# A change to a kernel

A Trainium2 kernel in raw Bass. Each change is traced through the code before it is run; then its result is given, and at the end why.

## The inputs

From the reference program:

~~~python
kernel_name = 'mk_gnn_ffn_d1_gnn_r8_b8a4d5'
~~~

The reference program's inputs, by name, type and shape:

~~~text
x: float32 [1250, 768]
src: int32 [41250]
dst: int32 [41250]
L0_gnn_W1: float32 [768, 768]
L0_gnn_att_src1: float32 [768]
L0_gnn_att_dst1: float32 [768]
L0_gnn_b1: float32 [768]
L0_gnn_W2: float32 [768, 768]
L0_gnn_att_src2: float32 [768]
L0_gnn_att_dst2: float32 [768]
L0_gnn_b2: float32 [768]
L0_ffn_Wqkv: float32 [768, 2304]
L0_ffn_Wproj: float32 [768, 768]
L0_ffn_Wrouter: float32 [768, 8]
L0_ffn_W1: float32 [8, 768, 384]
L0_ffn_W2: float32 [8, 384, 768]
L0_ffn_ln1_g: float32 [768]
L0_ffn_ln1_b: float32 [768]
L0_ffn_ln2_g: float32 [768]
L0_ffn_ln2_b: float32 [768]
~~~

## The kernel

This version passes the check below. Parts that the changes do not touch are left out, as marked.

~~~python
import math
import numpy as np
import concourse.bass as bass
from concourse import mybir
from contextlib import ExitStack
N = 1250
P = 125
T = N // P
D = 768
KD = D // 128
HALF = D // 2
EDGES = 41250
H = 12
HD = D // H
NE = 8
FF = 384
# ... lines 17 to 21 left out
GQ = 250
# ... lines 23 to 26 left out
BANK = 512
S = 128
TILES = (2 * N + NE * (S - 1)) // S
ROW = D + NE
# ... lines 31 to 104 left out
        self.eng, self.sem, self.base, self.turn, self.n = eng, sem, 0, 0, 0
    def did(self, ins):
        ins.then_inc(self.sem, 1)
        self.n += 1
    def wait(self):
        self.eng.wait_ge(self.sem, self.turn + (self.base + self.n))
    def loop(self, i, per):
        self.base, self.n, self.turn, self.per = self.base + self.n, 0, i * per, per
    def end(self, turns):
        assert self.n == self.per, (self.n, self.per)
        self.base, self.n, self.turn = self.base + turns * self.per, 0, 0
def build(nc, x, src, dst, gw1, gas1, gad1, gb1, gw2, gas2, gad2, gb2,
# ... lines 117 to 130 left out
    def put(name, shape, dt, at=None):
        n = int(np.prod(shape[1:])) * size[dt]
        n = (n + 31) // 32 * 32
        if at is None:
            at = top[0]
            top[0] += n
        put.end = at + n
        assert base + put.end <= nc.sbuf_usable_end, (name, put.end)
        return nc.alloc_sbuf_tensor_at(name, shape, dt, offset=base + at)
    ident = put("ident", [128, 128], f32)
# ... lines 141 to 148 left out
    MROW = top[0]
# ... lines 150 to 152 left out
    mrow = put("mrow", [T, P], f32r, at=MROW)
    assert put.end <= top[0]
    mcol = put("mcol", [P, 2, T], f32)
# ... lines 156 to 226 left out
    digit = put("digit", [128, 3, NCOLS], f32, at=put.end)
# ... lines 228 to 237 stand in the diff
    XT = FREE
    xthi = put("xthi", [128, KD, N], f32r, at=XT)
    xtlo = put("xtlo", [128, KD, N], f32r, at=put.end)
    VAT = put.end
    val = put("val", [P, H // 2, T, 128], f32, at=VAT)
# ... lines 243 to 245 left out
    q2 = put("q2", [128, 2, N], f32r, at=put.end)
# ... lines 247 to 251 left out
    wqst = put("wqst", [128, 2, KD, 128], f32, at=put.end)
# ... lines 253 to 262 stand in the diff
    oxlo = put("oxlo", [128, 2, D - 18], f32r, at=put.end)
# ... lines 264 to 266 left out
    wrst = put("wrst", [128, KD, NE], f32, at=put.end)
# ... lines 268 to 273 stand in the diff
    ythi = put("ythi", [128, KD, P], f32r, at=put.end)
    ytlo = put("ytlo", [128, KD, P], f32r, at=put.end)
    RINGS_END = put.end
    xg = put("xg", [S, 2, ROW], f32, at=RINGS)
# ... lines 278 to 292 left out
    both = put("both", [P, T, NE], f32, at=put.end)
# ... lines 294 to 310 left out
    index = put("index", [S, 2, TILES], i32, at=put.end)
    later = put("later", [S, 2, TILES], f32, at=put.end)
# ... lines 313 to 320 stand in the diff
    eslot = put("eslot", [S, TILES], i32, at=put.end)
    reach = put("reach", [S, TILES, NE + 1], f32, at=put.end)
    w1hi = put("w1hi", [128, 2, KD, FF], f32r, at=XT)
    w1lo = put("w1lo", [128, 2, KD, FF], f32r, at=put.end)
# ... lines 325 to 339 left out
    with ctx:
        ps = ctx.enter_context(nc.psum_tensor("ps", [128, 8 * BANK], f32))
        sems = {}
        def sem(name):
            if name not in sems:
                sems[name] = ctx.enter_context(nc.semaphore(name))
            return sems[name]
        def bank(b, rows=128, cols=BANK):
            return ps[0:rows, b * BANK:b * BANK + cols]
# ... lines 349 to 367 left out
        def alone(eng):
            eng.sem_inc(sem("passed"), 1)
# ... lines 370 to 379 left out
        def load_split_sp(sp, n, dram, stage, chunks):
            for k in chunks:
                if k >= 2:
                    sp.wait_ge(sem("w_lo"), KD * n + k - 1)
                sp.dma_start(stage[:, k % 2, :], dram[k * 128:(k + 1) * 128, :]).then_inc(sem(f"w_in{k % 2}"), 16)
        def split_act(act, n, stage, hi, chunks=range(KD)):
            for k in chunks:
                act.wait_ge(sem(f"w_in{k % 2}"), 16 * (KD // 2 * n + k // 2 + 1))
                act.activation(hi[:, k, :], stage[:, k % 2, :], ACT.Copy).then_inc(sem("w_hi"), 1)
        def split_pool(pool, n, stage, hi, lo, chunks=range(KD)):
            for k in chunks:
                pool.wait_ge(sem("w_hi"), KD * n + k + 1)
# ... lines 392 to 408 left out
            last.then_inc(sem("tile_raw"), 1)
# ... lines 410 to 415 left out
                pe.wait_ge(sem("tile_yfree"), T + t + 1)
# ... lines 417 to 422 left out
            last.then_inc(sem("tile_y"), 1)
# ... lines 424 to 439 left out
            act.wait_ge(sem("tile_raw"), T + t + 3)
            act.wait_ge(sem("tile_y"), T + t + 1)
            act.activation(halves(txhi2[:, t % 2, :]), two(0, 128, 3 * P), ACT.Relu).then_inc(sem("tile_hi"), 1)
        def result2(act, t):
            act.wait_ge(sem("tile_y"), T + t + 3)
# ... lines 445 to 491 left out
                .then_inc(sem("tile_yfree"), 1)
# ... lines 493 to 518 left out
            dve.wait_ge(sem("w_hi"), KD + k + 1)
# ... lines 520 to 565 left out
        def v_turn(pe, t):
# ... lines 567 to 574 left out
            last.then_inc(sem("tile_raw"), 1)
        def v_half(pe, t, h):
            u = t % 2
            if t == h == 0:
                pe.wait_ge(sem("w_lo"), 3 * KD)
            if h == 0:
                pe.wait_ge(sem("tile_lo"), 2 * T + t + 3)
                if t < 2:
                    pe.wait_ge(sem("agg_read"), 2 * T + t + 1)
                else:
# ... lines 585 to 591 stand in the diff
            act.wait_ge(sem("tile_raw"), 2 * T + t + 3)
            act.activation(xthi[:, :, t * P:(t + 1) * P].rearrange("p (a k) c -> p a k c", a=2),
                           two(t % 2 * 2, 128, 3 * P).rearrange("p a (k c) -> p a k c", k=3), ACT.Copy).then_inc(sem("tile_hi"), 1)
        def v_out(act, t):
            act.wait_ge(sem("tile_y"), 2 * T + t + 3)
            act.activation(val[:, :, t, :].rearrange("p (a r) c -> p a r c", a=2),
                           two(4 + 2 * (t % 2), P, HALF).rearrange("p a (r c) -> p a r c", c=128), ACT.Copy)\
                .then_inc(sem("tile_yfree"), 1)
        def v_lower(dve, t):
            dve.wait_ge(sem("tile_hi"), 2 * T + t + 1)
            dve.tensor_tensor(xtlo[:, :, t * P:(t + 1) * P].rearrange("p (a k) c -> p a k c", a=2),
                              two(t % 2 * 2, 128, 3 * P).rearrange("p a (k c) -> p a k c", k=3),
                              xthi[:, :, t * P:(t + 1) * P].rearrange("p (a k) c -> p a k c", a=2).bitcast(f32),
                              ALU.subtract).then_inc(sem("tile_lo"), 1)
# ... lines 606 to 624 left out
        def source_row1(act, n):
# ... lines 626 to 628 left out
            act.activation(srow[0:k, 0:rows], ps[0:k, SPARE:SPARE + rows], ACT.Copy).then_inc(sem("agg_esb"), 1)
# ... lines 630 to 639 left out
        def product_score1(dve, k):
            if k == 0:
                dve.wait_ge(sem("att_in"), 32)
            dve.wait_ge(sem("w_hi"), k + 1)
# ... lines 644 to 683 left out
            pe.wait_ge(sem("tile_yfree"), T * (n + 1) + 1)
            sums(0, 0, range(T - 1))
            pe.wait_ge(sem("tile_yfree"), T * (n + 1) + 2)
# ... lines 687 to 734 left out
        def leaky(dve, n, t):
            dve.wait_ge(sem("agg_raw"), t + (T * n + 1))
            if n == 0 and t == 1:
                dve.wait_ge(sem("tile_y"), T + 2)
# ... lines 739 to 759 left out
        def agg_dve(dve, order, n, before, finish, after):
            def maximum(t):
                far_max(dve, order, n, t)
                shift_sum(dve, order, n, t)
                shift(dve, order, n, t)
            def step(k):
# ... lines 766 to 783 left out
            maximum(2)
# ... lines 785 to 793 stand in the diff
        NUM_AT = ((8, 13, 18, 22), (9, 13, 18, 22))
# ... lines 795 to 800 stand in the diff
        def by_pool(j):
# ... lines 802 to 808 left out
        def attention_pe(pe):
            pe.sem_inc(sem("pv"), PV0)
            def project(p, between=None, ahead=None):
                pe.wait_ge(sem("wq_lo"), p + 2)
                if not isinstance(p, int):
                    pe.wait_ge(sem("m_set"), 3 * p)
                for m in range(2):
                    for c, (at, n) in enumerate(CHUNKS):
                        if m:
# ... lines 818 to 826 left out
            def rough(p, e, t):
                if t == 0:
                    pe.wait_ge(sem("q_lo"), 2 * p + e + 1)
# ... lines 830 to 841 stand in the diff
                last.then_inc(sem("rough"), 1)
# ... lines 843 to 858 stand in the diff
                    o = ps[0:P, (3 + b) * BANK + z * GQ:(3 + b) * BANK + (z + 1) * GQ]
                    pe.matmul(o, kst[:, e, kt * P:(kt + 1) * P], qst[:, e, g * GQ:(g + 1) * GQ],
                              start=True, stop=False)
                    last = pe.matmul(o, k2[:, e, kt * P:(kt + 1) * P], q2[:, e, g * GQ:(g + 1) * GQ],
                                     start=False, stop=True)
                last.then_inc(sem("st"), 1)
            def weighted(p, e, j):
# ... lines 866 to 868 left out
                if kp == 0:
                    pe.wait_ge(sem("o_row"), 2 * NG * p + (NG * e + g + 1))
                    if not (isinstance(p, int) and p == H // 2 - 1 and NG * e + g >= NG + 2):
                        pe.wait_ge(sem("o_part"), 2 * NG * p + (NG * e + g + 1))
                if j == 0:
                    pe.wait_ge(sem("v_set"), 2 * p + e + 1)
                b = (6 + (NG * e + g) % 2) * BANK
# ... lines 876 to 887 stand in the diff
                for j in range(LAG):
                    scores(p, e, j)
# ... lines 890 to 897 stand in the diff
                    scores(p, e, j)
                    aside(j - 0.5)
                    weighted(p, e, j - LAG)
                    aside(j)
# ... lines 902 to 904 left out
            def pair(p, last):
                head(p, 0, (p, 1))
                if not last:
                    tail(p, 0, (UNITS - 3, UNITS - 2))
                    project(p + 1, lambda: tail(p, 0, (UNITS - 1,)), lambda: start(p, 1))
                    head(p, 1, (p + 1, 0))
                    start(p + 1, 0, lambda j: weighted(p, 1, UNITS - LAG + j))
                else:
                    start(p, 1, lambda j: weighted(p, 0, UNITS - LAG + j))
                    head(p, 1, None)
                    tail(p, 1)
            for i in range(T - 2):
                v_turn(pe, i + 1)
                v_half(pe, i // 2, i % 2)
            v_turn(pe, T - 1)
            v_half(pe, T // 2 - 1, 0)
            pe.wait_ge(sem("tile_lo"), 3 * T + 2)
            project(0)
# ... lines 923 to 934 stand in the diff
        def attention_act(act):
            def split_qk(p):
                act.wait_ge(sem("wq_in"), 32 * p + 32)
                if not isinstance(p, int) or p > 0:
                    act.wait_ge(sem("qk_raw"), 6 * p)
                act.activation(wqhi[:, :, :, :].rearrange("p m k c -> p (m k c)"),
                               wqst[:, :, :, :].rearrange("p m k c -> p (m k c)"), ACT.Copy).then_inc(sem("wq_hi"), 1)
            def set_raw(p, chunks=range(6)):
                if (not isinstance(p, int) or p > 0) and chunks[0] == 0:
                    act.wait_ge(sem("qk_split"), 2 * p)
                for j in chunks:
# ... lines 946 to 948 left out
                    act.activation(raw[:, m, at:at + n], bank(c, 128, n), ACT.Copy).then_inc(sem("raw_set"), 1)
            def set_k(p, e):
                r = 64 * e
                act.wait_ge(sem("raw_set"), 6 * p + 6)
                act.wait_ge(sem("q_hi"), 2 * p + e + 1)
                act.activation(kst[64 - r:128 - r, e, :], raw[r:r + 64, 1, :], ACT.Copy).then_inc(sem("kst_set"), 1)
            def set_q(p, e):
                r = 64 * e
                act.activation(q2[r:r + 64, e, :], qst[r:r + 64, e, :].bitcast(f32), ACT.Copy).then_inc(sem("q2_set"), 1)
            def set_m(p, e, i):
                r = 64 * (1 - e)
                act.wait_ge(sem("m_raw"), 3 * p + (2 * e + i + 1))
                if i == 0:
# ... lines 962 to 971 stand in the diff
                    act.wait_ge(sem("v_set"), 2 * p + 2)
                b = (6 + (NG * e + g) % 2) * BANK
                act.activation(outt[64 * e:64 * e + HD, ds(p, 1), g * GQ:(g + 1) * GQ].rearrange("c o q -> c (o q)"),
                               ps[0:HD, b:b + GQ], ACT.Copy).then_inc(sem("o_part"), 1)
            def exps(p, e, between):
                for j in range(UNITS):
# ... lines 978 to 980 left out
                    act.activation(prhi[:, n % RING, :], bank(3 + n % 3, P, 2 * GQ), ACT.Exp, scale=float(HD) ** -0.5)
                    wait_lo(act, p, e, j - place(e, j)[1])
                    act.activation(prob[:, n % 3, :], bank(3 + n % 3, P, 2 * GQ), ACT.Exp, scale=float(HD) ** -0.5)\
                        .then_inc(sem("exp"), 1)
# ... lines 985 to 994 stand in the diff
                else:
                    for k in range(KD):
                        (steps, more)[k // 3][5 * (k % 3) + 9] = lambda k=k: split_act(act, 3, wpst, wphi, (k,))
                for g, j in enumerate(NUM_AT[0]):
                    steps[j] = lambda g=g: numerators(p, 0, g)
                if not isinstance(p, int) or p > 0:
                    steps[4] = lambda: numerators(p - 1, 1, NG - 1)
                exps(p, 0, steps)
                if not last:
                    for g, j in enumerate(NUM_AT[1]):
                        more[j] = lambda g=g: numerators(p, 1, g)
                    set_raw(p + 1, (0,))
                    numerators(p, 0, NG - 1)
                    set_raw(p + 1, range(1, 5))
                else:
                    more[4] = lambda: numerators(p, 0, NG - 1)
                    for t in range(2):
                        more[O_HI_AT[t]] = lambda t=t: o_hi(act, t)
                exps(p, 1, more)
            act.sem_inc(sem("exp"), 3)
            act.sem_inc(sem("o_part"), 2)
            for t in range(T // 2 - 1):
# ... lines 1017 to 1019 left out
                v_out(act, t)
                if t == 2:
                    split_qk(0)
            set_raw(0)
# ... lines 1024 to 1034 stand in the diff
            pair(H // 2 - 1, True)
        def lower_part(eng, p, e, j, done):
# ... lines 1037 to 1047 left out
        def attention_dve(dve, order):
            dve.sem_inc(sem("o_row"), 2)
            dve.sem_inc(sem("pr_lo"), 3)
            dve.wait_ge(sem("set_pool"), HEADS_CLEAR)
            def split(p, e, step):
                r = 64 * e
                if step == 0:
                    dve.wait_ge(sem("raw_set"), 6 * p + 3)
                    if not isinstance(p, int) or p > 0:
                        dve.wait_ge(sem("st"), PAIR * p + (UNITS * e - UNITS))
                    dve.tensor_copy(qst[r:r + 64, e, :], raw[r:r + 64, 0, :]).then_inc(sem("q_hi"), 1)
                elif step == 1:
                    dve.wait_ge(sem("raw_set"), 6 * p + 6)
                    dve.tensor_copy(kst[r:r + 64, e, :], raw[r:r + 64, 1, :]).then_inc(sem("k_hi"), 1)
                elif step == 2:
                    dve.wait_ge(sem("q_hi"), 2 * p + e + 1)
                    dve.tensor_tensor(qst[64 - r:128 - r, e, :], raw[r:r + 64, 0, :], qst[r:r + 64, e, :].bitcast(f32),
                                      ALU.subtract).then_inc(sem("q_lo"), 1)
                else:
                    dve.wait_ge(sem("k_hi"), 2 * p + e + 1)
                    dve.tensor_tensor(k2[r:r + 64, e, :], raw[r:r + 64, 1, :], kst[r:r + 64, e, :].bitcast(f32),
                                      ALU.subtract).then_inc(sem("qk_split"), 1)
            def maximum(p, e, t):
                dve.wait_ge(sem("rough"), 20 * p + (10 * e + t + 1))
                dve.tensor_reduce(mcol[:, e, t:t + 1], ps[0:P, 0:N], AX.X, ALU.max, negate=True).then_inc(sem("max"), 1)
            def pv_done(p, e, g):
                dve.wait_ge(sem("pv"), PAIR * p + (UNITS * e + 5 * g + 5 + PV0))
                if e == g == 0:
                    dve.wait_ge(sem("v_set"), 2 * p + 2)
# ... lines 1077 to 1079 left out
            def outputs(p, e, g):
                b = pv_done(p, e, g)
                dve.tensor_copy(zt[64 * e:64 * e + HD, g * GQ:(g + 1) * GQ], ps[HD:2 * HD, b:b + GQ]).then_inc(sem("o_row"), 1)
            def last_outputs(p, g):
# ... lines 1084 to 1088 left out
                dve.tensor_tensor(heads(p, 1, g), ps[0:HD, b:b + GQ], z, ALU.mult).then_inc(sem("o_row"), 1)
# ... lines 1090 to 1093 left out
            def quotients(p, g, both):
                order.wait()
                dve.wait_ge(sem("o_part"), 2 * NG * p + (g + 3))
                dve.tensor_tensor(heads(p, 0, g), heads(p, 0, g), zt[0:HD, g * GQ:(g + 1) * GQ], ALU.mult)
                if both:
                    last = dve.tensor_tensor(heads(p - 1, 1, g), heads(p - 1, 1, g), zt[HD:2 * HD, g * GQ:(g + 1) * GQ], ALU.mult)
                if isinstance(p, int) and p == H // 2 - 1 and g >= len(LAST_AT):
                    last.then_inc(sem("late_rows"), 1)
# ... lines 1102 to 1109 stand in the diff
                        ending(OUT_AT[e].index(j))
                    if j in steps:
                        steps[j]()
            def turn(p, both):
                steps = {LOWER_QK_AT[m]: lambda m=m: lower_qk(dve, p + 1, m) for m in range(2)}
                steps[LOWER_K2_AT] = lambda: split(p, 1, 3)
                head(p, 0, (p, 1), steps, lambda g: outputs(p, 0, g))
                for g in range(NG):
                    if g == 2:
                        outputs(p, 0, NG - 1)
                    inverse(p, g, both)
                    quotients(p, g, both)
                split(p + 1, 0, 0)
                split(p + 1, 0, 2)
                head(p, 1, (p + 1, 0), {SPLIT_AT: lambda: split(p + 1, 0, 1), SPLIT_AT + 1: lambda: split(p + 1, 0, 3)},
                     lambda g: outputs(p, 1, g))
                for step in (0, 2, 1):
                    split(p + 1, 1, step)
                outputs(p, 1, NG - 1)
            def last_turn(p):
                head(p, 0, (p, 1), {LOWER_K2_AT: lambda: split(p, 1, 3)}, lambda g: outputs(p, 0, g))
                outputs(p, 0, NG - 1)
                steps = {j: lambda g=g: inverse(p, g, True) for g, j in enumerate(LAST_AT)}
                steps.update({j + 2: lambda g=g: quotients(p, g, True) for g, j in enumerate(LAST_AT)})
                steps.update({j: lambda t=t: o_lo(dve, t) for t, j in enumerate(O_LO_AT)})
                head(p, 1, None, steps, lambda g: last_outputs(p, g))
                last_outputs(p, NG - 1)
                for g in range(len(LAST_AT), NG):
                    inverse(p, g, True)
                    quotients(p, g, True)
# ... lines 1140 to 1148 stand in the diff
                turn(i + 1, True)
            order.end(H // 2 - 2)
            last_turn(H // 2 - 1)
        def o_hi(act, t):
            if t >= 2:
                act.wait_ge(sem("o_y"), t - 1)
            act.wait_ge(sem("o_row"), NG * (H - 1) + (t // 2 + 3))
# ... lines 1156 to 1165 left out
        def o_pe(pe):
            def product(t):
                u = t % 2
                if t == 0:
                    pe.wait_ge(sem("exp"), PAIR * H // 2 + 3)
                if t == 1:
                    pe.wait_ge(sem("o_row"), NG * H + 2)
                pe.wait_ge(sem("o_lo"), t + 1)
                if t >= 2:
                    pe.wait_ge(sem("o_read"), t - 1)
# ... lines 1176 to 1183 left out
            def turn(t):
                if t == T - 1:
                    pe.wait_ge(sem("n2_row"), T)
                else:
                    pe.wait_ge(sem("n2_row"), t + 1)
                if t >= 1:
                    pe.wait_ge(sem("rows_lo"), t)
                for k in range(KD):
                    if t == T - 1 and k == KD // 2:
                        last.then_inc(sem("tile_raw"), 1)
                        pe.wait_ge(sem("n2_row"), T + 1)
                    at = k // 3 * BANK + k % 3 * P
                    last = pe.transpose(ps[:, at:at + P], xnr[:, t % 2, k * 128:(k + 1) * 128], ident[0:P, 0:P])
                last.then_inc(sem("rows_raw"), 1)
# ... lines 1198 to 1218 left out
            pe.wait_ge(sem("o_read"), T - 1)
# ... lines 1220 to 1238 left out
        def experts_pe(pe):
            def turn(j):
                pe.wait_ge(sem(f"g_in{j % 4}"), 16 * (j // 4 + 1))
                pe.wait_ge(sem("rows_lo"), T + j)
                for k in range(KD):
                    at = k // 3 * BANK + k % 3 * S
                    last = pe.transpose(ps[:, at:at + S], rows(j)[:, k * 128:(k + 1) * 128], ident[:, :])
                last.then_inc(sem("rows_raw"), 1)
# ... lines 1247 to 1293 left out
        def _(sp):
# ... lines 1295 to 1324 left out
            def weights2(k):
                if k < 2:
                    sp.wait_ge(sem("tile_y"), T + 2)
# ... lines 1328 to 1330 left out
                sp.dma_start(wst[:, k % 2, :], gw2[k * 128:(k + 1) * 128, :]).then_inc(sem(f"w_in{k % 2}"), 16)
# ... lines 1332 to 1335 left out
            def row_in(t):
# ... lines 1337 to 1341 left out
                else:
                    sp.wait_ge(sem("tile_raw"), T + t + 1)
# ... lines 1344 to 1365 left out
            sp.wait_ge(sem("tile_y"), 2 * T + 2)
# ... lines 1367 to 1377 left out
            def v_in(t):
                if t >= 3:
                    sp.wait_ge(sem("tile_raw"), 2 * T + t)
# ... lines 1381 to 1383 left out
            def load_qk(p):
                sp.wait_ge(sem("wq_lo"), p + 1)
                for m in range(2):
                    sp.dma_start(wqst[:, m, :, :], wqkv.rearrange("(k r) c -> r k c", r=128)[:, :, ds(m * D + p * 128, 128)])\
                        .then_inc(sem("wq_in"), 16)
# ... lines 1389 to 1395 stand in the diff
            for t in range(T - 2):
# ... lines 1397 to 1408 left out
            def m_row(p, e):
                r = 64 * (1 - e)
                tiles = TURNED_M[1 - e][0]
                sp.wait_ge(sem("m_set"), 3 * p + (2 * e + 1))
                sp.dma_start(q2[r:r + 1, e, 0:tiles * P].bitcast(f32).rearrange("o (t c) -> o t c", t=tiles),
                             mrow[0:tiles, :].bitcast(f32)).then_inc(sem("m_in"), 16)
# ... lines 1415 to 1425 left out
            sp.wait_ge(sem("qk_raw"), 6 * (H // 2))
# ... lines 1427 to 1433 left out
            sp.dma_start(row2[:, 0, :], bcast(ln2g)).then_inc(sem("lnrow_in"), 16)
            sp.wait_ge(sem("w_lo"), 4 * KD)
# ... lines 1436 to 1451 stand in the diff
            sp.dma_start(xg_d.rearrange("(t p) c -> p t c", p=P)[:, :, D:ROW], gate[:, :, :]).then_inc(sem("gates_out"), 16)
# ... lines 1453 to 1464 left out
        def _(pool):
# ... lines 1466 to 1470 left out
            pool.sem_inc(sem("set_pool"), 1)
# ... lines 1472 to 1477 left out
            pool.sem_inc(sem("set_pool"), 1)
            order.did(pool.iota(iota[:, :], [[1, COUNTS_IN_ROW]], base=0, channel_multiplier=0, allow_small_or_imprecise_dtypes=True))
            order.wait()
            pool.sem_inc(sem("set_pool"), 1)
# ... lines 1482 to 1490 left out
            pool.sem_inc(sem("set_pool"), 1)
# ... lines 1492 to 1500 left out
            pool.sem_inc(sem("set_pool"), 1)
            pool.sem_inc(sem("wq_lo"), 1)
            def set_v(p, e, part):
                values = val[:, ds(p, 1), :, HD * e:HD * (e + 1)].rearrange("p o t c -> p (o t) c")
# ... lines 1505 to 1515 stand in the diff
                    if by_pool(j):
                        lower_part(pool, p, e, j, "pr_lo_pool")
                    if j in steps:
                        steps[j]()
            pool.sem_inc(sem("pr_lo_pool"), 3)
            pool.wait_ge(sem("agg_sum"), 2 * T + 2)
            order.did(pool.memset(q2[:, :, :].bitcast(f32), 0.0))
# ... lines 1523 to 1525 left out
            order.did(pool.memset(k2[64:65, 0, :].bitcast(f32), 1.0))
# ... lines 1527 to 1541 stand in the diff
            head(H // 2 - 1, 0, steps)
            head(H // 2 - 1, 1, more)
# ... lines 1544 to 1563 left out
            pool.sem_inc(sem("route_consts"), 1)
            for t in range(T):
                u = t % 2
                pool.wait_ge(sem("o_read"), t + 1)
# ... lines 1568 to 1591 left out
            pool.sem_inc(sem("marked"), 1)
# ... lines 1593 to 1607 left out
        def _(pe):
            pe.sem_inc(sem("tile_raw"), 2)
            pe.sem_inc(sem("tile_y"), 2)
# ... lines 1611 to 1626 left out
                last.then_inc(sem("tile_raw"), 1)
# ... lines 1628 to 1632 left out
                            pe.wait_ge(sem("w_hi"), k + 1)
# ... lines 1634 to 1642 left out
                    last.then_inc(sem("tile_y"), 1)
# ... lines 1644 to 1647 left out
                    pe.wait_ge(sem("tile_yfree"), t + 1)
# ... lines 1649 to 1654 left out
                    last.then_inc(sem("tile_y"), 1)
# ... lines 1656 to 1672 left out
            def tile_all(j):
                pe.wait_ge(sem("cnt_read"), j + 1)
                for h in range(DIGITS):
# ... lines 1676 to 1678 left out
                    def turn(r, first, last):
                        for u in range(8):
                            pe.wait_ge(sem("ohg_ready"), r * 8 + (ALL_STEPS * c + u + 1))
                            pe.matmul(bank(3, P, PACK), ohdg[:, u % 4, :], ohsg[:, u % 4, :],
                                      start=first and u == 0, stop=last and u == 7).then_inc(sem("ohg_free"), 1)
# ... lines 1684 to 1709 left out
                                    pe.wait_ge(sem("tile_yfree"), T + 1 + (i > 0))
# ... lines 1711 to 1733 left out
        def _(act):
# ... lines 1735 to 1753 left out
                act.wait_ge(sem("tile_raw"), t + 1)
# ... lines 1755 to 1759 left out
                act.wait_ge(sem("tile_raw"), t + 3)
                if t in SOURCES_AT:
                    source_row1(act, SOURCES_AT.index(t))
                act.wait_ge(sem("tile_y"), t + 1)
                act.activation(halves(txhi[:, t % 2, :]), two(0, 128, 3 * P), ACT.Copy).then_inc(sem("tile_hi"), 1)
            def result1(t):
                act.wait_ge(sem("tile_y"), t + 3)
# ... lines 1767 to 1781 left out
                act.activation(whi2[:, k, :], wst[:, k % 2, :], ACT.Copy).then_inc(sem("w_hi"), 1)
# ... lines 1783 to 1790 left out
                act.activation(whi[:, k, :], wall[:, k, :], ACT.Copy).then_inc(sem("w_hi"), 1)
# ... lines 1792 to 1874 left out
            def ahead(k):
                if k == 2:
# ... lines 1877 to 1883 stand in the diff
                    v_higher(act, 1)
# ... lines 1885 to 1888 left out
            def last_hi():
                act.wait_ge(sem("logit_raw"), T - 1)
                act.wait_ge(sem("tile_raw"), 3 * T + 3)
# ... lines 1892 to 1906 left out
            act.activation(wrhl[:, :, 0:NE], wrst[:, :, :], ACT.Copy).then_inc(sem("route_act"), 1)
# ... lines 1908 to 1916 left out
            def split_w1(j):
# ... lines 1918 to 1920 left out
                act.activation(w1hi[:, j % 2, :, :].rearrange("p k c -> p (k c)"),
                               w1all[:, ds(e, 1), :, :].rearrange("p o k c -> p (o k c)"), ACT.Copy).then_inc(sem("w1_hi"), 1)
# ... lines 1923 to 1937 left out
            def gelu(j):
# ... lines 1939 to 1941 left out
                act.activation(gel[:, :], bank(2, S, FF), ACT.Gelu).then_inc(sem("gelu"), 1)
# ... lines 1943 to 1955 left out
            act.wait_ge(sem("w1_in"), 16 * NE)
# ... lines 1957 to 1982 left out
        def _(dve):
            order = Order(dve, sem("dve_order"))
            dve.sem_inc(sem("tile_lo"), 2)
            dve.sem_inc(sem("tile_yfree"), 2)
# ... lines 1987 to 2018 left out
                dve.wait_ge(sem("w_hi"), k + 1)
# ... lines 2020 to 2037 left out
                    .then_inc(sem("tile_yfree"), 1)
# ... lines 2039 to 2047 left out
                dve.wait_ge(sem("w_hi"), KD + k + 1)
# ... lines 2049 to 2069 left out
            def tile_all(j):
                for h in range(DIGITS):
                    c = DIGITS * j + h
                    nodes = iota[:, :].rearrange("p (c four) -> p c four", four=DIGITS)[:, :, h]
                    def turn(r, first):
                        for u in range(8):
                            dve.wait_ge(sem("ohg_free"), r * 8 + (ALL_STEPS * c + u + 5))
                            if first and u == 0:
                                s_col = d_col = selfc[:, j:j + 1]
                            else:
                                q = r * 8 + (u - 1)
                                s_col, d_col = edge[:, 0, ds(q, 1)], edge[:, 1, ds(q, 1)]
                            dve.tensor_scalar(ohdg[:, u % 4, :], iota[:, j * P:(j + 1) * P], d_col, None, ALU.is_equal)
                            dve.tensor_scalar(ohsg[:, u % 4, :], nodes, s_col, None, ALU.is_equal).then_inc(sem("ohg_ready"), 1)
# ... lines 2084 to 2203 left out
            dve.tensor_scalar(flag[0:1, 0:1], ps[0:1, 2 * BANK:2 * BANK + 1], 0.0, None, ALU.is_gt).then_inc(sem("start_dve"), 1)
# ... lines 2205 to 2216 left out
            with dve.Else():
                order.n = at_branch
                dve.memset(ps[0:P, 2 * BANK:4 * BANK], 0.0).then_inc(sem("cleared"), 1)
# ... lines 2220 to 2244 left out
            def finish2(t, u):
# ... lines 2246 to 2248 left out
                dve.sem_inc(sem("agg_read"), 1)
                dve.sem_inc(sem("x1_row"), 1)
# ... lines 2251 to 2261 left out
                    dve.wait_ge(sem(f"xres_in{u}"), 32 * ((k - 2) // 2 + 1))
                    order.did(dve.tensor_tensor(xres[:, u, :], xres[:, u, :], brow[:, :], ALU.add))
# ... lines 2264 to 2270 stand in the diff
                if k in (T, T + 1):
# ... lines 2272 to 2283 left out
            def residual(t):
# ... lines 2285 to 2292 left out
                dve.sem_inc(sem("o_read"), 1)
                moments(row, u, 0, "c")
            def last_residual():
# ... lines 2296 to 2305 left out
                dve.sem_inc(sem("o_read"), 1)
# ... lines 2307 to 2316 left out
            def last_lo():
                dve.wait_ge(sem("tile_hi"), 3 * T + 1)
                dve.tensor_tensor(ytlo[:, 0:3, :], bank(0, 128, 3 * P).rearrange("p (k c) -> p k c", k=3),
                                  ythi[:, 0:3, :].bitcast(f32), ALU.subtract).then_inc(sem("tile_lo"), 1)
                dve.wait_ge(sem("rows_hi"), T)
                dve.tensor_tensor(ytlo[:, 3:KD, :], bank(1, 128, 3 * P).rearrange("p (k c) -> p k c", k=3),
                                  ythi[:, 3:KD, :].bitcast(f32), ALU.subtract).then_inc(sem("rows_lo"), 1)
            def top(t):
# ... lines 2325 to 2329 left out
                dve.sem_inc(sem("logit_read"), 1)
# ... lines 2331 to 2390 left out
            tiles, cum, first, limit = (ecol[:, c, :] for c in range(4))
# ... lines 2392 to 2531 left out
~~~

## The check

Each version is built for the chip and then run in the instruction-level simulator with its race detector on. The run must end, and the outputs must be finite and agree with the reference within bounds. A version can fail by a data race, a semaphore race, a deadlock, NaN or inf, wrong values, a read of memory that it has not written, or a refusal by the build. The simulator fills memory that was never written with NaN and refuses most reads of bytes that still belong to an earlier tile. The race detector takes semaphore waits and drains, with what follows from them, as order. Queue order serves between TensorE's matmuls and transposes, except in the row-tile case below; on another engine it does not order a compute instruction's write after an earlier compute instruction's read, whatever the distance. It also counts as data races, when nothing orders them, two engines on one PSUM bank and 32-partition quadrant, reads included; two matmuls from different row tiles of one tiling mode into one bank and quadrant; and two Pool instructions in which different Q7 cores both read or both write the same 16 partitions, the cores being counted from each operand's start partition. A wait on an engine's compute instruction covers its earlier compute instructions. Most reads of SBUF or PSUM bytes last written under another tensor's name are refused, padding included.

## Change 1, to the kernel above

~~~diff
--- before.py
+++ after.py
@@ -228,10 +228,10 @@
     xres = put("xres", [P, 2, D], f32, at=W2AT)
     xab = put("xab", [P, D], f32, at=put.end)
     xnb = put("xnb", [P, D], f32, at=put.end)
-    wvhi = put("wvhi", [128, KD, D], f32r, at=put.end)
     WVAT = put.end
-    wvst = put("wvst", [128, KD, D], f32, at=WVAT)
-    wvlo = put("wvlo", [128, KD, D], f32r, at=WVAT)
+    wv = put("wv", [128, 2, 2, KD, HALF], f32r, at=WVAT)
+    wvs = put("wvs", [128, 2, 2, KD, HALF], f32, at=WVAT)
+    VTIN = put.end
     vtin = put("vtin", [P, 3, D], f32, at=put.end)
     lnrow = put("lnrow", [P, 2, D], f32, at=ATT)
     GRAPH_TOP = top[0]
@@ -253,10 +253,13 @@
     prob = put("prob", [P, 3, 2 * GQ], f32, at=put.end)
     prhi = put("prhi", [P, RING, 2 * GQ], f32r, at=put.end)
     prlo = put("prlo", [P, RING, 2 * GQ], f32r, at=put.end)
-    vhi = put("vhi", [P, 2, T, 128], f32r, at=put.end)
-    vlo = put("vlo", [P, 2, T, HD], f32r, at=put.end)
+    vhi1 = put("vhi1", [P, T, 128], f32r, at=put.end)
+    vlo1 = put("vlo1", [P, T, HD], f32r, at=put.end)
     zt = put("zt", [128, N], f32, at=put.end)
-    ATT_END = put.end
+    assert put.end <= VTIN
+    vhi0 = put("vhi0", [P, T, 128], f32r, at=VTIN)
+    vlo0 = put("vlo0", [P, T, HD], f32r, at=put.end)
+    vhi, vlo = (vhi0, vhi1), (vlo0, vlo1)
     wphi = put("wphi", [128, KD, D], f32r, at=XT)
     wplo = put("wplo", [128, KD, D], f32r, at=put.end)
     oxhi = put("oxhi", [128, 2, D - 18], f32r, at=put.end)
@@ -268,6 +271,7 @@
     wrhl = put("wrhl", [128, KD, 2 * NE], f32r, at=put.end)
     assert put.end <= VAT
     w1all = put("w1all", [128, NE, KD, FF], f32, at=HEADS)
+    xain1 = put("xain1", [P, D], f32, at=put.end - 4 * KD * FF)
     RINGS = put.end
     accr = put("accr", [P, 2, D], f32, at=RINGS)
     xnr = put("xnr", [P, 2, D], f32, at=put.end)
@@ -313,8 +317,7 @@
     twice = put("twice", [P, T], f32, at=put.end)
     marked = put("marked", [P, 2, T], f32, at=put.end)
     mark16 = put("mark16", [P, 2 * T], f16, at=put.end)
-    xain1 = put("xain1", [P, D], f32, at=max(ATT_END, put.end))
-    xg3 = put("xg3", [S, ROW], f32, at=put.end - 4 * D)
+    xg3 = put("xg3", [S, ROW], f32, at=put.end)
     gslot = put("gslot", [S, TILES], f32, at=put.end)
     gjunk = put("gjunk", [S, 2, NE], f32, at=put.end)
     upto = put("upto", [S, NE], i32, at=put.end)
@@ -585,7 +588,7 @@
                     pe.wait_ge(sem("tile_yfree"), 2 * T + t + 1)
             for k in range(KD):
                 last = three(pe, bank(4 + 2 * u + h, P, HALF), xthi[:, k, t * P:(t + 1) * P], xtlo[:, k, t * P:(t + 1) * P],
-                             wvhi[:, k, h * HALF:(h + 1) * HALF], wvlo[:, k, h * HALF:(h + 1) * HALF], k == 0, k == KD - 1)
+                             wv[:, h, 0, k, :], wv[:, h, 1, k, :], k == 0, k == KD - 1)
             if h == 1:
                 last.then_inc(sem("tile_y"), 1)
         def v_higher(act, t):
@@ -785,9 +788,11 @@
             for k in range(T + 3):
                 step(k)
             dve.wait_ge(sem("agg_w"), T * (n + 1))
+        MAXIMA = 2 * BANK + 256
         PV0 = UNITS + RING
         PAIR = 2 * UNITS
         ROUGH_AT = ((3, 5, 7, 9, 11, 13, 15, 17, 19, 21), (6, 8, 9.5, 11, 12.5, 14, 15.5, 17, 20, 21.5))
+        FIRST_ROUGH_AT = (2.5,) + ROUGH_AT[0][1:]
         OUT_AT = ((9, 13, 19, 23), (8, 14, 19, 23))
         MAXIMA_AT = ((23,), (18.5, 23))
         TURNED_M = ((T,), (8, T))
@@ -795,6 +800,10 @@
         O_HI_AT, O_LO_AT = (18, 21), (20, 24)
         LAST_AT = (1, 5, 10)
         SPLIT_AT, SET_K_AT, SET_Q_AT, SPLIT_QK_AT, LOWER_QK_AT, LOWER_K2_AT = 2, (0, 3), 7, 9, (12, 14), 17
+        def first(p, e):
+            return isinstance(p, int) and p == 0 and e == 0
+        def rough_at(p, e):
+            return FIRST_ROUGH_AT if first(p, e) else ROUGH_AT[e]
         def place(e, j):
             n = UNITS * e + j
             return n % 3, 2 if n < 2 else 3
@@ -830,12 +839,8 @@
                     pe.wait_ge(sem("k_hi"), 2 * p + e + 1)
                     pe.wait_ge(sem("kst_set"), 2 * p + e + 1)
                     pe.wait_ge(sem("raw_set"), 6 * p + 6)
-                    if e == 1:
-                        pe.wait_ge(sem("m_set"), 3 * p + 2)
                 else:
                     pe.wait_ge(sem("max"), 20 * p + 10 * e + t)
-                    if e == 0 and t == TURNED_M[1][0]:
-                        pe.wait_ge(sem("m_set"), 3 * p + 1)
                 for c, (a, b) in enumerate(((0, 512), (512, 1024), (1024, N))):
                     last = pe.matmul(bank(c, P, b - a), qst[:, e, t * P:(t + 1) * P],
                                      kst[:, e, a:b], start=True, stop=True)
@@ -843,16 +848,20 @@
             def maxima(p, e, i):
                 tiles = TURNED_M[1 - e][i]
                 pe.wait_ge(sem("max"), 20 * p + 10 * e + tiles)
+                if e or i:
+                    pe.wait_ge(sem("m_set"), 3 * p + e + 1)
                 if i == 0:
-                    last = pe.transpose(ps[0:tiles, 0:P], mcol[:, e, 0:tiles], ident[0:P, 0:P])
+                    last = pe.transpose(ps[0:tiles, MAXIMA:MAXIMA + P], mcol[:, e, 0:tiles], ident[0:P, 0:P])
                 else:
                     for t in range(TURNED_M[1 - e][0], T):
-                        at = (t - TURNED_M[1 - e][0]) * P
+                        at = MAXIMA + (t - TURNED_M[1 - e][0]) * P
                         last = pe.transpose(ps[0:1, at:at + P], mcol[:, e, t:t + 1], ident[0:P, 0:P])
                 last.then_inc(sem("m_raw"), 1)
             def scores(p, e, j):
                 g, kp = j // 5, j % 5
                 b, ago = place(e, j)
+                if first(p, e) and j * GQ == 5 * TURNED_M[1][0] * P:
+                    pe.wait_ge(sem("m_set"), 2)
                 pe.wait_ge(sem("exp"), PAIR * p + (UNITS * e + j - ago + 1 + 3))
                 for z in range(2):
                     kt = 2 * kp + z
@@ -876,12 +885,12 @@
                 for z in range(2):
                     kt = 2 * kp + z
                     hi, lo = prhi[:, r, z * GQ:(z + 1) * GQ], prlo[:, r, z * GQ:(z + 1) * GQ]
-                    pe.matmul(ps[:, b:b + GQ], vhi[:, e, kt, :], hi, start=kt == 0, stop=False)
-                    pe.matmul(ps[0:HD, b:b + GQ], vlo[:, e, kt, :], hi, start=False, stop=False)
-                    last = pe.matmul(ps[:, b:b + GQ], vhi[:, e, kt, :], lo, start=False, stop=kt == T - 1)
+                    pe.matmul(ps[:, b:b + GQ], vhi[e][:, kt, :], hi, start=kt == 0, stop=False)
+                    pe.matmul(ps[0:HD, b:b + GQ], vlo[e][:, kt, :], hi, start=False, stop=False)
+                    last = pe.matmul(ps[:, b:b + GQ], vhi[e][:, kt, :], lo, start=False, stop=kt == T - 1)
                 last.then_inc(sem("pv"), 1)
             def start(p, e, between=lambda j: None):
-                pe.wait_ge(sem("m_set"), 3 * p + (e + 2))
+                pe.wait_ge(sem("m_set"), 1 if first(p, e) else 3 * p + (e + 2))
                 pe.wait_ge(sem("m_in"), 32 * p + (16 * e + 16))
                 pe.wait_ge(sem("qk_split"), 2 * p + (e + 1))
                 pe.wait_ge(sem("q2_set"), 2 * p + (e + 1))
@@ -890,8 +899,8 @@
                     between(j)
             def head(p, e, other):
                 def aside(at):
-                    if other is not None and at in ROUGH_AT[e]:
-                        rough(*other, ROUGH_AT[e].index(at))
+                    if other is not None and at in rough_at(p, e):
+                        rough(*other, rough_at(p, e).index(at))
                     if other is not None and at in MAXIMA_AT[e]:
                         maxima(*other, MAXIMA_AT[e].index(at))
                 for j in range(LAG, UNITS):
@@ -923,12 +932,13 @@
             v_half(pe, T // 2 - 1, 1)
             for t in range(T):
                 rough(0, 0, t)
+                if t == T - 1:
+                    pe.wait_ge(sem("tile_yfree"), 3 * T + 1)
+                    start(0, 0)
+                v_half(pe, (T + t) // 2, t % 2)
                 if t == TURNED_M[1][0] - 1:
                     maxima(0, 0, 0)
-                v_half(pe, (T + t) // 2, t % 2)
             maxima(0, 0, 1)
-            pe.wait_ge(sem("tile_yfree"), 3 * T + 2)
-            start(0, 0)
             with pe.Fori(0, H // 2 - 1) as p:
                 pair(p, False)
             pair(H // 2 - 1, True)
@@ -962,10 +972,10 @@
                     if e == 1 or not isinstance(p, int) or p > 0:
                         act.wait_ge(sem("m_in"), 32 * p + 16 * e)
                     tiles = TURNED_M[1 - e][0]
-                    act.activation(mrow[0:tiles, :], bank(0, tiles, P), ACT.Copy).then_inc(sem("m_set"), 1)
+                    act.activation(mrow[0:tiles, :], ps[0:tiles, MAXIMA:MAXIMA + P], ACT.Copy).then_inc(sem("m_set"), 1)
                 else:
                     at = P * TURNED_M[1 - e][0]
-                    act.activation(q2[r:r + 1, e, at:N], bank(0, 1, N - at), ACT.Copy).then_inc(sem("m_set"), 1)
+                    act.activation(q2[r:r + 1, e, at:N], ps[0:1, MAXIMA:MAXIMA + N - at], ACT.Copy).then_inc(sem("m_set"), 1)
             def numerators(p, e, g):
                 act.wait_ge(sem("pv"), PAIR * p + (UNITS * e + 5 * g + 5 + PV0))
                 if e == g == 0:
@@ -985,10 +995,14 @@
                     if j in between:
                         between[j]()
             def pair(p, last):
-                steps = {SET_K_AT[0]: lambda: set_k(p, 1), SET_Q_AT: lambda: set_q(p, 1), MAXIMA_AT[0][0]: lambda: set_m(p, 1, 0)}
+                steps = {SET_Q_AT: lambda: set_q(p, 1), MAXIMA_AT[0][0]: lambda: set_m(p, 1, 0)}
                 more = {}
+                if first(p, 0):
+                    steps[1] = last_values
+                else:
+                    steps[SET_K_AT[0]] = lambda: set_k(p, 1)
                 if not last:
-                    steps[SPLIT_QK_AT] = lambda: split_qk(p + 1)
+                    steps[6 if first(p, 0) else SPLIT_QK_AT] = lambda: split_qk(p + 1)
                     more = {LAG - 1: lambda: set_raw(p + 1, (5,)), SET_K_AT[1]: lambda: set_k(p + 1, 0),
                             SET_Q_AT: lambda: set_q(p + 1, 0), math.ceil(MAXIMA_AT[1][0]): lambda: set_m(p + 1, 0, 0),
                             MAXIMA_AT[1][1]: lambda: set_m(p + 1, 0, 1)}
@@ -1024,11 +1038,14 @@
             set_k(0, 0)
             v_out(act, T // 2 - 1)
             set_q(0, 0)
-            for t in range(T // 2, T):
-                if t == T - 1:
+            for t in range(T // 2, T - 1):
+                if t == T - 2:
                     set_m(0, 0, 0)
                 v_out(act, t)
-            set_m(0, 0, 1)
+            set_k(0, 1)
+            def last_values():
+                v_out(act, T - 1)
+                set_m(0, 0, 1)
             pair(0, False)
             with act.Fori(0, H // 2 - 2) as i:
                 pair(i + 1, False)
@@ -1102,8 +1119,8 @@
             def head(p, e, other, steps, ending):
                 for j in range(UNITS):
                     for at in (j - 0.5, j):
-                        if other is not None and at in ROUGH_AT[e]:
-                            maximum(*other, ROUGH_AT[e].index(at))
+                        if other is not None and at in rough_at(p, e):
+                            maximum(*other, rough_at(p, e).index(at))
                     if not by_pool(j):
                         lower_part(dve, p, e, j, "pr_lo")
                     if j in OUT_AT[e]:
@@ -1140,9 +1157,10 @@
             for step in range(4):
                 split(0, 0, step)
             for t in range(T):
+                if t == T - 1:
+                    for step in (0, 2, 1):
+                        split(0, 1, step)
                 maximum(0, 0, t)
-            for step in (0, 2, 1):
-                split(0, 1, step)
             turn(0, False)
             with dve.Fori(0, H // 2 - 2) as i:
                 order.loop(i, NG)
@@ -1389,7 +1407,7 @@
             x_in(0)
             x_in(1)
             for k in range(KD):
-                sp.dma_start(wvst[:, k, :], wqkv[k * 128:(k + 1) * 128, 2 * D:3 * D]).then_inc(sem(f"w_in{k % 2}"), 16)
+                sp.dma_start(wvs[:, :, 1, k, :], wqkv[k * 128:(k + 1) * 128, 2 * D:3 * D].rearrange("r (h c) -> r h c", h=2)).then_inc(sem(f"w_in{k % 2}"), 16)
             sp.wait_ge(sem("scored"), scores2(T, 0))
             sp.dma_start(lnrow[:, 0, :], bcast(ln1g)).then_inc(sem("lnrow_in"), 16)
             sp.dma_start(lnrow[:, 1, :], bcast(ln1b)).then_inc(sem("lnrow_in"), 16)
@@ -1436,16 +1454,20 @@
             sp.dma_start(row2[:, 1, :], bcast(ln2b)).then_inc(sem("lnrow_in"), 16)
             leave(sp, "sync")
             enter(sp, "sync", PH_ATT)
+            def w1_in(e):
+                sp.dma_start(w1all[:, e, :, :], w1.rearrange("e (k r) f -> e r k f", r=128)[e, :, :, :]).then_inc(sem("w1_in"), 16)
             for t in range(T):
                 u = t % 2
-                if t < NE:
-                    sp.dma_start(w1all[:, t, :, :], w1.rearrange("e (k r) f -> e r k f", r=128)[t, :, :, :]).then_inc(sem("w1_in"), 16)
+                if t < NE - 1:
+                    w1_in(t)
                 if t + 2 < T:
                     sp.wait_ge(sem("o_read"), t + 1)
                     residual_in(t + 2)
                 sp.wait_ge(sem("n2_row"), t + 1 if t < T - 1 else T + 1)
                 for a, b in CUTS:
                     sp.dma_start(xg_d[t * P + a:t * P + b, 0:D], xnr[a:b, u, :]).then_inc(sem(f"xg_out{u}"), 16)
+            sp.wait_ge(sem("o_read"), T)
+            w1_in(NE - 1)
             for u in range(2):
                 sp.wait_ge(sem(f"xg_out{u}"), 16 * T)
             sp.wait_ge(sem("route_dve"), GATES)
@@ -1505,11 +1527,11 @@
                 if part == 0:
                     pool.wait_ge(sem("pv"), PAIR * p + (UNITS * e - UNITS + PV0))
                     alone(pool)
-                    pool.tensor_copy(vhi[:, e, :, 0:HD], values).then_inc(sem("v_hi"), 1)
+                    pool.tensor_copy(vhi[e][:, :, 0:HD], values).then_inc(sem("v_hi"), 1)
                 else:
                     pool.wait_ge(sem("v_hi"), 2 * p + (e + 1))
                     alone(pool)
-                    pool.tensor_tensor(vlo[:, e, :, :], values, vhi[:, e, :, 0:HD].bitcast(f32), ALU.subtract)\
+                    pool.tensor_tensor(vlo[e][:, :, :], values, vhi[e][:, :, 0:HD].bitcast(f32), ALU.subtract)\
                         .then_inc(sem("v_set"), 1)
             def head(p, e, steps):
                 for j in range(UNITS):
@@ -1527,15 +1549,32 @@
             order.did(pool.memset(k2[0:1, 1, :].bitcast(f32), 1.0))
             order.wait()
             pool.sem_inc(sem("set_pool"), 1)
-            pool.wait_ge(sem("tile_y"), 3 * T + 2)
-            order.did(pool.memset(vhi[:, :, :, HD:].bitcast(f32), 1.0))
-            order.wait()
-            pool.wait_ge(sem("tile_yfree"), 3 * T + 2)
-            set_v(0, 0, 0)
-            set_v(0, 0, 1)
-            with pool.Fori(0, H // 2 - 1) as p:
-                head(p, 0, {0: lambda: set_v(p, 1, 0), 5: lambda: set_v(p, 1, 1)})
+            def first_values(a, b):
+                order.wait()
+                order.did(pool.tensor_copy(vhi0[:, a:b, 0:HD], val[:, 0, a:b, 0:HD]))
+                order.wait()
+                alone(pool)
+                order.did(pool.tensor_tensor(vlo0[:, a:b, :], val[:, 0, a:b, 0:HD], vhi0[:, a:b, 0:HD].bitcast(f32), ALU.subtract))
+                order.wait()
+            def last_values():
+                pool.wait_ge(sem("tile_yfree"), 3 * T + 2)
+                first_values(T - 1, T)
+                pool.sem_inc(sem("v_hi"), 1)
+                pool.sem_inc(sem("v_set"), 1)
+            def ones_set():
+                order.did(pool.memset(vhi1[:, :, HD:].bitcast(f32), 1.0))
+                order.wait()
+                set_v(0, 1, 0)
+            pool.wait_ge(sem("tile_raw"), 3 * T + 2)
+            order.did(pool.memset(vhi0[:, :, HD:].bitcast(f32), 1.0))
+            pool.wait_ge(sem("tile_yfree"), 3 * T + 1)
+            first_values(0, T - 1)
+            def turn(p, steps):
+                head(p, 0, steps)
                 head(p, 1, {0: lambda: set_v(p + 1, 0, 0), 5: lambda: set_v(p + 1, 0, 1)})
+            turn(0, {0: last_values, 2: ones_set, 5: lambda: set_v(0, 1, 1)})
+            with pool.Fori(0, H // 2 - 2) as i:
+                turn(i + 1, {0: lambda: set_v(i + 1, 1, 0), 5: lambda: set_v(i + 1, 1, 1)})
             steps, more = {0: lambda: set_v(H // 2 - 1, 1, 0), 5: lambda: set_v(H // 2 - 1, 1, 1)}, {}
             for k in range(KD):
                 (steps, more)[k // 3][5 * (k % 3) + 10] = lambda k=k: split_pool(pool, 3, wpst, wphi, wplo, (k,))
@@ -1877,7 +1916,7 @@
                     for m in range(2):
                         act.wait_ge(sem(f"w_in{m}"), 16 * (KD // 2 * 3))
                 if 0 <= k - 2 < KD:
-                    act.activation(wvhi[:, k - 2, :], wvst[:, k - 2, :], ACT.Copy).then_inc(sem("w_hi"), 1)
+                    act.activation(wv[:, :, 0, k - 2, :], wvs[:, :, 1, k - 2, :], ACT.Copy).then_inc(sem("w_hi"), 1)
                 if k == T:
                     v_higher(act, 0)
                 if k == T + 1:
@@ -2264,7 +2303,7 @@
             def after2(k):
                 if 0 <= k - 3 < KD:
                     dve.wait_ge(sem("w_hi"), KD * 2 + k - 2)
-                    dve.tensor_tensor(wvlo[:, k - 3, :], wvst[:, k - 3, :], wvhi[:, k - 3, :].bitcast(f32),
+                    dve.tensor_tensor(wv[:, :, 1, k - 3, :], wvs[:, :, 1, k - 3, :], wv[:, :, 0, k - 3, :].bitcast(f32),
                                       ALU.subtract).then_inc(sem("w_lo"), 1)
                 if T - 3 <= k < T:
                     v_affine(dve, k - (T - 3))
~~~

### Trace

1. The hunks, in order.
 - SBUF: `wvhi`/`wvst`/`wvlo` become `wv` and `wvs` at one address, [128, 2, 2, KD, HALF]. `VTIN` marks its end.
 - `vhi`/`vlo` split per head: `vhi1`, `vlo1` in the ring area, `vhi0`, `vlo0` at `VTIN`. `xain1` moves into the tail of `w1all`; `xg3` moves.
 - `v_half` reads `wv[:, h, 0/1, k, :]`.
 - `MAXIMA = 2 * BANK + 256` holds the transposed maxima, formerly bank 0. `FIRST_ROUGH_AT`, `first` and `rough_at` are new.
 - `rough` loses its `m_set` waits; `maxima` gains one; `scores` waits on `m_set` once; `start` waits for 1 in the first head.
 - `attention_pe`: `start(0, 0)` moves before the last `v_half`.
 - ACT: `set_m` reads MAXIMA; `last_values` holds the last `v_out` and `set_m(0,0,1)`; `set_k(0, 1)` moves earlier.
 - DVE: `split(0,1,0/2/1)` moves before the last `maximum`.
 - SP: `w1_in(NE - 1)` moves after the residuals. Pool: `first_values`, `last_values`, `ones_set`, peeled turn 0.

2. Sizes of `wv`. The old layout is wvhi KD*D*4 = 18432 bytes plus 18432 shared by wvst/wvlo, 36864 in all. The new one is 2*2*6*384*4 = 36864. `wvs[:, :, 1, k, :]` is the staging and `wv[:, :, 1, k, :]` overwrites it in place, as wvlo did over wvst. The half h=0 occupies the first 18432 bytes and h=1 the next. ACT writes `wv[:, :, 0, k]` from `wvs[:, :, 1, k]` under f32, then DVE writes slot 1. No slot-0 byte is read before ACT writes it. Each operand is [128, 2, 384], three dims or fewer, and the DMA steps partitions in dim 0 only. The race between the DVE in-place write and its own read has the old shape.

3. Why halves? Does anything in the attention area now overlap half 1 while the last `v_half(T-1, 1)` still reads it? `start(0, 0)` now runs before `v_half(9, 1)`, so scores, exps and lower parts can write prob/prhi/prlo before that v_half completes. PE order: at t=9, `rough(0,0,9)`, wait `tile_yfree` 3T+1, `start`, then `v_half((10+9)//2=9, 1)`. The half reads `wv[:, 1, ...]`, bytes WVAT+18432 to WVAT+36864 = VTIN. The ring buffers prob (3*500*4=6000), prhi, prlo (RING*2000 each) are written by ACT after `st`. Their place relative to WVAT depends on W2AT, ATT and lines 243-245 and 247-251, which are left out. `assert put.end <= VTIN` bounds vhi1, vlo1 and zt: vhi1 5120, vlo1 10*64*4=2560, zt 5000, total 12680 bytes, so these can sit within the last 18432 bytes.

4. The remaining writers of those bytes: zt is first written by `outputs(p,0,0)` after `pv`; vhi1 by Pool in `ones_set`, and vlo1 by Pool in `set_v(0, 1, 1)`. If prlo ended exactly at VTIN-12680, the last 5752 bytes of half 1 would be ring space. Slot use: LAG scores are issued by `start`, and the exps of units 0 and 1 can write prhi slots 0 and 1 before `v_half(9,1)` ends. Low slots of prhi and prlo sit lower. Slots late in prlo, near RING-1, are written only after later scores, which PE issues after `v_half(9,1)`; PE order puts their `st` after that half, and matmuls complete in program order as the Trainium skill's TensorE page states. So a wait on a later `st` covers the half. Only prlo slots below LAG could clash, and their offset is in left-out lines.

5. Pool's `ones_set` at step 2 comes after `last_values` at step 0, which waits `tile_yfree` 3T+2. That count needs the last `v_out`, after `tile_y` 3T+2, after `v_half(9,1)`. So vhi1 is safe.

6. vhi0 at VTIN lies over `vtin`, 3*768*4 = 9216 bytes; vhi0+vlo0 is 7680. `vtin` is read by the v_turn transposes. Pool waits `tile_raw` 3T+2: it starts at 2, each phase adds T, so 3T+2 is the last v_turn (t=9). The DMA fills of `vtin` precede those transposes. The memset of vhi0 columns 64 to 127 is therefore ordered. A DVE `v_affine` writer, if it works there, precedes its transpose. Closed.

7. `first_values(0, 9)` waits `tile_yfree` 3T+1. The base is 2 plus 3T after ten v_outs, so 3T+1 is nine outs, t=0..8. Pool copies val of head 0 for those tiles. `val[:, 0, a:b, 0:HD]` is [125, 9, 64]: legal. `order.wait()` precedes the copy; `order.did` on the copy, then wait, then subtract. Tile 9 follows in `last_values`, which then increments `v_hi` and `v_set` by one each after `order.wait()`, giving the counts `set_v(0,0,*)` gave. PE's `weighted(0,0,0)` waits `v_set` 1. Does `set_v(0,1,0)` wait on `pv` PAIR*0+UNITS-UNITS+PV0 = PV0, met at once? Yes; vhi1 has no earlier reader.

8. Deadlock question: `weighted(0,0,0)` in `head` at j=LAG needs `v_set` 1, thus ACT's last `v_out`, which sits in ACT's `steps[1]` of the first head, after exp units 0 and 1 (two exps). Those need `st` 1 and 2, from `start` with LAG units, and `wait_lo` at j minus `place` ago is met by seeds. `pr_lo` is seeded 3 on both. PE `start` waits `m_set` 1: `set_m(0,0,0)` runs on ACT at t=8 before `v_out(8)`, needing `m_raw` 1. `maxima(0,0,0)` runs at t = 7 after `v_half(8,1)`: before. `start` also waits `m_in`, q2_set 1, qk_split 1: `m_row` on SP follows `m_set` 1. `tile_yfree` 3T+1 is nine outs; ACT reaches `v_out(8)` from `v_half(8,1)`, issued at t=7. No cycle here.

9. `scores` in `start`: the wait `m_set` 2 fires when j*250 == 5*8*125 = 5000, j=20, i.e. g=4, q columns 1000 to 1249. `set_m(0,0,1)` fills q2 from at=1000. Units 0 to 19 read q columns 0 to 999, filled by `m_row` with 8 tiles. This agrees. `set_m(0,0,1)` needs `m_raw` 2 from `maxima(0,0,1)`, issued after `v_half(9,1)`: that waits `max` 10, and DVE's `maximum(0,0,9)` follows `split(0,1,0/2/1)`.

10. Those splits: `split(0,1,0)` waits `raw_set` 3 and writes `qst[64:128, 1]`; step 2 waits `q_hi` 2; step 1 `raw_set` 6. All met. DVE's first `lower_part` comes later in `turn`; `scores` itself waits `exp` j-ago+4, up to `exp` 4 for j=3; ACT gives 2 exps before `last_values`, whose `set_m` waits on `m_raw` 2. PE must finish `start` (LAG units) before `v_half(9,1)` and `maxima`. If LAG is such that `scores(LAG-1)` needs ACT exps beyond two, a cycle appears. For j<2 ago is 2, later 3: j=4 waits `exp` 4-3+4=5, with seed 3, so two exps: met after ACT's j=1. j=5 needs three exps. LAG above 5 would hang; `more = {LAG - 1: ..., SET_K_AT[1]=3}` and PV0 = UNITS + RING leave LAG in unseen lines. Does `steps[1]` run after exp j=1? The loop puts `between[j]()` after the exp, so two are done.

11. PSUM: place gives banks 3, 4, 5 (n%3) for scores. v_half uses bank 4+2u+h: t=9, u=1, h=1 is bank 7; v_half(9,0) bank 6; v_half(8,*) banks 4, 5 (u=0). `start` writes 3, 4, 5: banks 4, 5 are read by `v_out(8)`, whose finish is `tile_yfree` 3T+1. Exactly covered. `v_out(9)` reads banks 6, 7; `weighted` writes 6 after `v_set` 1, after that read.

12. MAXIMA in bank 2, columns 256 to 511. Rough's third chunk is bank 2 columns 0 to 225, so no column overlap. Transposes of 125 columns fit; two reach 250. But bank and quadrant count: for i=0, ACT's `set_m` reads bank 2 quadrant 0 while PE's next `rough` writes bank 2 and DVE's `maximum` reads `ps[0:P, 0:N]`, bank 2 included. The removed lines in `rough` are precisely the waits `m_set` 3p+1 at e=0, t=8, and `m_set` 3p+2 at e=1. Is another wait present? For the first head: `maxima(0,0,0)` is issued at t=7 after rough 7; it waits `max` 8. At t=8 `rough(0,0,8)` waits only `max` 8, then writes bank 2 with no wait for ACT's `mrow` copy out of bank 2 quadrant 0.

13. Could that be closed by a wait between? PE between `maxima(0,0,0)` and `rough(0,0,8)` has nothing. After it, `v_half(9,0)` waits on `tile_yfree` or `tile_lo`, later than the rough. ACT's copy waits on `m_raw` 1, and is queued behind `v_out(7)`. So PE's write of bank 2 by rough(0,0,8) and ACT's read of bank 2 partitions 0 to 7 are unordered. DVE's `maximum(0,0,8)` read of bank 2 likewise. The Trainium skill's PSUM page says a collision needs only the bank and quadrant, not the same bytes, and the check counts reads too. The distinct columns do not save it.

14. The loop turns repeat it: `maxima(p,1,0)` at j=23 is followed, in `head(p,1)`, by `rough(p+1,0,0)` at j=6; `start(p,1)` waits `m_set` 3p+3-1... = 3p+3, covering 3p+2 before that. `maxima(p+1,0,0)` at 18.5 and rough at 20, 21.5 (tiles 8, 9) have no `m_set` wait, so the loop shares the fault.

15. Weighing. The space layout and LAG are unseen and remain small risks. The collision of ACT's `set_m` read with PE's `rough` write in bank 2, quadrant 0, is met early in attention and rests on a removed wait. Forecast: a data race over the PSUM bank, reported by the detector.

Verdict before the run: it fails with a data race (chance of passing: 10 in 100).

### Result

The version failed with a data race.

~~~text
PsumBankConflict: PSUM bank conflict (core 0): Activation READ(ps) and the earlier PE WRITE(ps) both use PSUM bank 2, partitions 0-31, and nothing orders them: the earlier instruction is PE instruction #3165 and engine Activation is only synchronized with PE instructions through #3162.
Prior Instruction I-9248 :  PE Matmult out=[dt.float32@ps_set+1024:[[4096, 125], [1, 226]]] in=[dt.float32r@kst_127_set+1024:[[2500, 128], [1, 226]], dt.float32r@qst_125_set+1000:[[2500, 128], [1, 125]]] start_tensor_calc=True stop_tensor_calc=True tile_size=(128, 128) tile_position=(0, 0)  update:S[rough]++1
Current Instruction I-14338 : ACT Activation wait:S[m_raw]>=1 out=[dt.float32r@mrow_61_set:[[125, 8], [1, 125]]] in=[dt.float32@ps_set+1280:[[4096, 8], [1, 125]], 0, 1, 0] func=ActivationFunctionType.Copy  update:S[m_set]++1
~~~

## Trying a fix

Step 12 found this: PE #3165 is the `rough` chunk, ACT the `m_raw` 1 copy at `MAXIMA`, bank 2. Both removed `m_set` waits return; no bank is spare. Separately, `RINGS = put.end` follows `xain1`, so `xg` lies over expert 7 of `w1all`; `RINGS` moves back.

~~~diff
--- before.py
+++ after.py
@@ -272,6 +272,6 @@
     assert put.end <= VAT
     w1all = put("w1all", [128, NE, KD, FF], f32, at=HEADS)
-    xain1 = put("xain1", [P, D], f32, at=put.end - 4 * KD * FF)
     RINGS = put.end
+    xain1 = put("xain1", [P, D], f32, at=RINGS - 4 * KD * FF)
     accr = put("accr", [P, 2, D], f32, at=RINGS)
     xnr = put("xnr", [P, 2, D], f32, at=put.end)
@@ -840,6 +840,10 @@
                     pe.wait_ge(sem("kst_set"), 2 * p + e + 1)
                     pe.wait_ge(sem("raw_set"), 6 * p + 6)
+                    if e == 1:
+                        pe.wait_ge(sem("m_set"), 3 * p + 2)
                 else:
                     pe.wait_ge(sem("max"), 20 * p + 10 * e + t)
+                    if e == 0 and t == TURNED_M[1][0]:
+                        pe.wait_ge(sem("m_set"), 3 * p + 1)
                 for c, (a, b) in enumerate(((0, 512), (512, 1024), (1024, N))):
                     last = pe.matmul(bank(c, P, b - a), qst[:, e, t * P:(t + 1) * P],
~~~

Tile 8 now follows `m_set` 1, and `rough(p, 1, 0)` follows 3p+2, which also covers q2 before unit 20. ACT's copies need only transposes already issued, so no cycle appears. `RINGS` returns to the end of `w1all`, 6144 bytes higher, as before the change; `xg3` starts no later than it did. Left-out lines still hide where half 1 of `wv` meets the rings, and what `xain1` overlies during attention. Chance of passing: 66 in 100.

The patched version passed the check.

The pass confirms the restored `m_set` waits, which cure the race but leave `MAXIMA` without the freedom it was moved for; nothing was run on a chip. The `RINGS` hunk is not proven: whether the overlap was ever live rests on left-out lines. "no bank is spare" is false for `maxima(0, 0, 0)`: in the printed lines bank 3 is idle until `start`. "need only transposes" omits `m_in`, and the two exps and the last `v_out` that stand before `set_m(0, 0, 1)` on ACT; PE has issued what these need before `rough(0, 1, 0)` waits, so there is still no cycle. `scores` still has its dead `m_set` wait.

## Why change 1 failed

The rule is the check's, shared by the Trainium skill's PSUM page: two engines conflict by bank and quadrant, not by column. Before the change the maxima lay in bank 0, which `rough` writes too, and its two `m_set` waits protected those of `maxima(p, 0, 0)` and `maxima(p, 0, 1)`. A chip is exposed too: the page measures `PSUM_COLLISION` and wrong reads for overlapping PE writes and ACT reads, disjoint columns included.

The trace in hindsight. Steps 12 and 13 decided it, naming the very pair reported. They leave out `rough(0, 1, 0)`, which had lost its wait against the copy in `set_m(0, 0, 1)` as well.

Step 9, "the wait `m_set` 2 fires", is false: PE issues j = 20 inside `pe.Fori`, where `first(p, e)` is False, so it is not emitted. Order still holds in the failing version: that unit waits `exp` 21, 18 beyond the seed, and `set_m(0,0,1)` precedes the third on ACT. In the patched version the restored wait of `rough(p, 1, 0)` for 3p+2 covers it sooner.

Step 3, "total 12680 bytes", omits `put`'s rounding to 32: `zt` takes 5024, total 12704; step 4's 5752 becomes 5728, and those would be the first bytes of half 1, not its last, since `vhi1`, `vlo1` and `zt` would fill its end. Step 3 also has ACT write `prlo`, but the printed `exps` writes only `prhi` and `prob`; `lower_part` runs on DVE and Pool.

Step 14's "3p+3-1..." is a slip: the wait is for 3p+3, the increment of `set_m(p, 1, 0)` itself, so it covers that read and not only 3p+2. Of the two pairs that the step names in the loop, only the second is unordered.

Steps 10 and 15 call LAG unseen, but `ROUGH_AT[0]` holds 3 and `head` starts at LAG, so LAG is at most 3. Steps 3 and 4 rested on left-out offsets; the patched version leaves those offsets as they were, and it passed the check.

Step 1 notes that `xain1` moves into the tail of `w1all`, but not that `RINGS = put.end` then follows it and drops by 6144 bytes.

To carry over. When a PSUM scratch area moves to spare columns of a bank that matmuls still write, check every removed wait against the reader's bank and quadrant, since disjoint columns do not separate two engines.
